# A change to a kernel

A Trainium2 kernel in raw Bass. Each change is traced through the code before it is run; then its result is given, and at the end why.

## The inputs

From the reference program:

~~~python
kernel_name = 'mk_adaln_d2_jaxref_r8_4572e6'
~~~

The reference program's inputs, by name, type and shape:

~~~text
L0_attn_x: float32 [2, 1024, 128]
L0_attn_W_r: float32 [128, 128]
L0_attn_b_r: float32 [128]
L0_attn_W_k: float32 [128, 128]
L0_attn_b_k: float32 [128]
L0_attn_W_v: float32 [128, 128]
L0_attn_b_v: float32 [128]
L0_attn_W_td: float32 [128, 128]
L0_attn_b_td: float32 [128]
L0_attn_global_decay: float32 [128]
L0_ffn_wqkv: float32 [2, 128, 1536]
L0_ffn_q_scale: float32 [2, 64]
L0_ffn_k_scale: float32 [2, 64]
L0_ffn_wo: float32 [2, 512, 128]
L0_ffn_ln_g: float32 [2, 128]
L0_ffn_ln_b: float32 [2, 128]
L0_ffn_w1: float32 [2, 128, 682]
L0_ffn_b1: float32 [2, 682]
L0_ffn_w2: float32 [2, 341, 128]
L0_ffn_b2: float32 [2, 128]
L0_c: float32 [2, 128]
L0_wmod: float32 [128, 768]
L1_attn_nu_log: float32 [64]
L1_attn_theta_log: float32 [64]
L1_attn_gamma_log: float32 [64]
L1_attn_B_re: float32 [64, 128]
L1_attn_B_im: float32 [64, 128]
L1_attn_C_re: float32 [128, 64]
L1_attn_C_im: float32 [128, 64]
L1_attn_D: float32 [128, 128]
L1_ffn_router_w: float32 [8, 128]
L1_ffn_router_bias: float32 [8]
L1_ffn_sw1: float32 [128, 256]
L1_ffn_sw3: float32 [128, 256]
L1_ffn_sw2: float32 [256, 128]
L1_ffn_ew1: float32 [8, 128, 128]
L1_ffn_ew2: float32 [8, 128, 128]
L1_c: float32 [2, 128]
L1_wmod: float32 [128, 768]
~~~

## The kernel

This version passes the check below. Parts that the changes do not touch are left out, as marked.

~~~python
from contextlib import ExitStack
import numpy as np
import concourse.bass as bass
from concourse import mybir
F32 = mybir.dt.float32
BF16 = mybir.dt.bfloat16
I32 = mybir.dt.int32
ALU = mybir.AluOpType
ACT = mybir.ActivationFunctionType
AX = mybir.AxisListType
P = 128
B, T = 2, 1024
NTOK = B * T
NT = NTOK // P
GW = 512
NG = NTOK // GW
GPB = NG // B
TPG = GW // P
LAYERS = 2
H, DH = 8, 64
W = 64
INNER = H * DH
HID = 341
HCH = [(0, 128), (128, 128), (256, 85)]
NE = 8
SEQ = 16
NCH = T // SEQ
PASSES = 4
EPS = 1e-5
TWO_PI = 6.283185
V_BR, V_BK, V_BV, V_BTD, V_GD = range(5)
V_LNG, V_LNB, V_B2 = 5, 7, 9
V_B1 = 11
V_C = 23
V_NU, V_TH, V_GAM, V_SGN = 27, 28, 29, 30
NV = 31
SA, CA, GA, SB, CB, GB = range(6)
class Steps:
    def __init__(self, eng, sem):
        self.eng, self.sem, self.base, self.n = eng, sem, 0, 0
    def did(self, ins):
        ins.then_inc(self.sem, 1)
        self.n += 1
    def sync(self):
        self.eng.wait_ge(self.sem, self.base + self.n)
    def one(self, ins):
        self.did(ins)
        self.sync()
    def enter(self, i, per):
        self.start, self.per = self.base + self.n, per
        self.base, self.n = self.start + i * per, 0
    def leave(self, times):
        assert self.n == self.per, (self.n, self.per)
        self.base, self.n = self.start + times * self.per, 0
def program(nc, a, out):
    with ExitStack() as ctx:
        def sb(name, shape, dt=F32):
            return ctx.enter_context(nc.sbuf_tensor(name, shape, dt))
        def ps(name, shape):
            return ctx.enter_context(nc.psum_tensor(name, shape, F32))
        def sem(name):
            return ctx.enter_context(nc.semaphore(name))
# ... lines 63 to 78 left out
        before = sb("before", [P, NE, NE])
        ropeb = sb("ropeb", [P, NT // B, 4, DH])
        qks = sb("qks", [P, 2, 2, DH])
        rope = sb("rope", [P, NT, 4, DH])
        half = sb("half", [P, 16])
        mod = sb("mod", [P, 2, 6, 2])
# ... lines 85 to 88 left out
        zero = sb("zero", [P, 1])
        zeros = sb("zeros", [P, P])
        zeros2 = sb("zeros2", [P, 4])
        x_cm = sb("x_cm", [P, NTOK])
# ... lines 93 to 122 left out
        pT = sb("pT", [P, H, P])
        vAB = sb("vAB", [P, 2, 2, H * (DH + 1)])
        vA, vB = (vAB[:, k, :, :].rearrange("p u (h d) -> p u h d", h=H) for k in range(2))
        ph = vAB[:, :, :, :].rearrange("p k u n -> p (k u n)")[:, 0:B * (T + 1)].rearrange("p (b t) -> p b t", b=B)
        orc = sb("orc", [P, H])
# ... lines 128 to 134 left out
        cnti = sb("cnti", [1, 8], I32)
        cntf = sb("cntf", [1, 8])
        psQK = ps("psQK", [P, 2, GW])
        psS = ps("psS", [P, 2, GW])
        psO = ps("psO", [P, 2, GW])
        psT0 = ps("psT0", [P, GW])
        psT1 = ps("psT1", [P, GW])
        names = """ld_x ld_ew ld_c ld_wr ld_wa ld_wq ld_wl ld_lru ld_moe ld_out st_out
            init silu_c mod_mm mod_fin mod_sc
            ln_t1 ln_var ln_rstd ln_norm ln_t2 ln_out
            xT_fill xT_evac
            kv_mm ek_ready gek_ready ekv_ready sb_ready den_ready r_mm r_ready rcp_ready quot_ready cur_ready x_mixed
            dve dve_b act_own pool_own fallback fallback_b rope_ready tabs_phase tabs_ready z_ready hsA_ready
            staged qk_mm sq_done ssq_done rope_ab rope_c rn_ready q_ready k_ready
            v_fill v_evac qT_fill qT_evac kT_fill kT_evac pT_fill pT_evac oT_fill oT_evac
            s_done negmax p_ready pv_done va_up va_low o_norm
            wo_done zmid hsM_ready g_mm a_mm gelu_done hg_done w2_done
            bu_mm bu_half lru_g lru_m1 lru_m2 lru_a y_done xmid_ready
            rt_mm sig_done pairs_ready better_ready comb_ready sh_mm sh_act sh_h ey_done eh_mm eh_act ey_used acc_done
            gb_mm gb_ready fx_t out_ready""".split()
        s = {n: sem(n) for n in names}
        block = ctx.enter_context(nc.Block())
        def gsl(g):
            return slice(g * GW, (g + 1) * GW)
        def bof(g):
            return g // GPB
        def ln_no(stage, g):
            return stage * NG + g
        def stat_bank(n):
            if n >= 4 * NG:
                bank = psS[:, 1, :] if late_kind(n) else psT0[:, :]
            elif n in (2 * NG, 3 * NG):
                bank = psQK[:, 1, :]
            else:
                bank = psS[:, 0, :] if n // NG == 1 and n % 2 else psT0[:, :]
            return bank.rearrange("p (n d) -> p n d", n=TPG)
        def stat_flat(n):
            return stat_bank(n).rearrange("p n d -> p (n d)")
        def w2_bank(l, g):
            return psT0[:, :] if g >= NG - 2 and l + 1 < LAYERS else psQK[:, 1, :]
        def out_bank(n):
            return psO[:, 1, :] if n >= 4 * NG and late_kind(n) else psT1[:, :]
        late_order = [(0, 0), (0, 1)]
        for g in range(NG + 1):
            late_order += [(k, h) for k, h in ((1, g - 1), (0, g + 2)) if 0 <= h < NG and (k or h > 1)]
        def late_ln(kind, g):
            return 4 * NG + late_order.index((kind, g))
        def late_kind(n):
            return late_order[n - 4 * NG][0] if n < 6 * NG - 1 else 0
        def bank_before(n):
            if n < 4 * NG + 2:
                return n
            return max([k + 1 for k in range(4 * NG, n) if late_kind(k) == late_kind(n)], default=4 * NG)
        def passed(l, i):
            return l * (NT - 1) + i + 1
        def tile(i):
            return slice(i * P, (i + 1) * P) if isinstance(i, int) else bass.ds(i * P, P)
        def some(count):
            return not (isinstance(count, int) and count <= 0)
        UNR = 3
        sg = sq[:, 0:P].rearrange("p (n e) -> p n e", n=NT)
        sel = sq[:, P:2 * P].rearrange("p (n e) -> p n e", n=NT)
        comb = sq[:, 2 * P:3 * P].rearrange("p (n e) -> p n e", n=NT)
        den = sq[:, 3 * P:3 * P + NT]
        big4 = ra[:, :].rearrange("p (n e j) -> p n e j", n=NT, e=NE)
        big5 = rb[:, :].rearrange("p (n e j) -> p n e j", n=NT, e=NE)
        sh4 = [P, NT, NE, NE]
        @block.sync
        def _(sp):
            xr = a["x"].rearrange("b t d -> (b t) d").rearrange("(n p) d -> p n d", p=P)
            for g in range(NG):
                sp.dma_start(xt[:, g * TPG:(g + 1) * TPG, :], xr[:, g * TPG:(g + 1) * TPG, :]).then_inc(s["ld_x"], 16)
            sp.dma_start(wrkv[:, :, :], a["wrkv"]).then_inc(s["ld_wr"], 16)
            sp.dma_start(tvec, a["tvec"].to_broadcast([P, T])).then_inc(s["ld_lru"], 16)
            sp.dma_start(wlru[:, :, :], a["wlru"]).then_inc(s["ld_lru"], 16)
            sp.dma_start(identb[:, :], a["identb"]).then_inc(s["ld_wa"], 16)
            sp.dma_start(ropeb[:, :, :, :], a["rope"]).then_inc(s["ld_wa"], 16)
            sp.dma_start(masks[:, :, :], a["masks"]).then_inc(s["ld_wa"], 16)
            sp.dma_start(qks[:, :, :, :], a["qks"].to_broadcast([P, 2, 2, DH])).then_inc(s["ld_wa"], 16)
            for l in range(LAYERS):
                if l:
                    sp.wait_ge(s["v_fill"], NT * l)
                sp.dma_start(wqkv[:, :], a["wqkv"][l]).then_inc(s["ld_wq"], 16)
                if l:
                    sp.wait_ge(s["z_ready"], NG * l)
                sp.dma_start(wo[:, :, :], a["wo"][l].rearrange("(c p) n -> p c n", p=P)).then_inc(s["ld_wl"], 16)
                sp.dma_start(w1[:, :], a["w1"][l]).then_inc(s["ld_wl"], 16)
                sp.dma_start(w2[:, 0:2, :], a["w2"][l, 0:256, :].rearrange("(c p) n -> p c n", p=P)).then_inc(s["ld_wl"], 16)
                sp.dma_start(w2[0:HID - 256, 2, :], a["w2"][l, 256:HID, :]).then_inc(s["ld_wl"], 16)
                if l == 0:
                    for dst, name in ((wsh[:, :, :], "wsh"), (wsh2[:, :, :], "wsh2"), (wrt[:, :], "wrt"),
                                      (before[:, :, :], "before")):
                        sp.dma_start(dst, a[name]).then_inc(s["ld_moe"], 16)
                    sp.dma_start(rbias[:, :], a["rbias"].to_broadcast([P, NE])).then_inc(s["ld_moe"], 16)
                    sp.wait_ge(s["x_mixed"], NG)
                    sp.dma_start(ew1, a["ew1"]).then_inc(s["ld_ew"], 16)
                    sp.dma_start(ew2, a["ew2"]).then_inc(s["ld_ew"], 16)
            outr = out.rearrange("b t d -> (b t) d").rearrange("(n p) d -> p n d", p=P)
            for g in range(NG):
                sp.wait_ge(s["out_ready"], TPG * (g + 1))
                sp.dma_start(outr[:, g * TPG:(g + 1) * TPG, :], big[:, 4, gsl(g)].rearrange("p (n d) -> p n d", n=TPG)).then_inc(s["st_out"], 16)
            sp.wait_ge(s["st_out"], 16 * NG)
        @block.scalar
        def _(act):
            act.dma_start(ident[:, :], a["ident"]).then_inc(s["ld_c"], 16)
            act.dma_start(vec[:, :], a["vec"]).then_inc(s["ld_c"], 16)
            act.dma_start(wmod[:, :, :], a["wmod"]).then_inc(s["ld_c"], 16)
            own = Steps(act, s["act_own"])
            act.wait_ge(s["ld_c"], 48)
            act.activation(silc[:, :], vec[:, V_C:V_C + 4], ACT.Silu).then_inc(s["silu_c"], 1)
            def ln_norm(n, src=None):
                act.wait_ge(s["ln_rstd"], n + 1)
                if n >= 2:
                    act.wait_ge(s["ln_t2"], n - 1)
                src = stat_bank(n) if src is None else src
                for k in range(TPG):
                    act.activation(lnx[:, n % 2, k, :], src[:, k, :], ACT.Identity, bias=nmr[:, n % 2, k:k + 1],
                                   scale=rst[:, n % 2, k:k + 1]).then_inc(s["ln_norm"], 1)
            def ln_out(n, dst, scale, bias):
                act.wait_ge(s["ln_t2"], n + 1)
                act.activation(dst, out_bank(n), ACT.Identity, bias=bias, scale=scale).then_inc(s["ln_out"], 1)
            def mixer_norm(g):
                ln_norm(ln_no(0, g), xt[:, g * TPG:(g + 1) * TPG, :])
            def mixer_out(g):
                act.wait_ge(s["xT_fill"], g + 1)
                act.activation(x_cm[:, gsl(g)], psT0[:, :], ACT.Copy).then_inc(s["xT_evac"], 1)
                if g == 0:
                    act.wait_ge(s["mod_sc"], 1)
                b = bof(g)
                ln_out(ln_no(0, g), hsA[:, gsl(g)], mod[:, 0, CA, b:b + 1], mod[:, 0, SA, b:b + 1])
# ... lines 265 to 277 left out
            for g in range(NG):
                act.wait_ge(s["r_mm"], g + 1)
                own.one(act.activation(rsg[:, gsl(g)], psQK[:, g % 2, :], ACT.Sigmoid, bias=vec[:, V_BR:V_BR + 1]))
                act.activation(rsg[:, gsl(g)], rsg[:, gsl(g)], ACT.Copy, scale=20.0).then_inc(s["r_ready"], 1)
            def squares(n, part):
                act.wait_ge(s["qk_mm"], 2 * n + part + 1)
                if some(n):
                    act.wait_ge(s["ssq_done"], 2 * n - 1 + part)
                act.activation(sq[:, part * INNER:(part + 1) * INNER], psQK[:, part, :], ACT.Square).then_inc(s["sq_done"], 1)
            def stack_out(g):
                b = bof(g)
                ln_out(ln_no(1, g), z[:, gsl(g)], mod[:, 0, CB, b:b + 1], mod[:, 0, SB, b:b + 1])
            act.wait_ge(s["tabs_phase"], 1)
            act.activation(tcos, tcos, ACT.Sin, scale=TWO_PI).then_inc(s["tabs_ready"], 1)
            act.activation(tsin[:, :], tsin[:, :], ACT.Sin, scale=sc[:, 8:9]).then_inc(s["tabs_ready"], 1)
            ln_norm(ln_no(1, 0))
            for g in range(NG):
                stack_out(g)
                if g + 1 < NG:
                    ln_norm(ln_no(1, g + 1))
                if g == 1:
                    squares(0, 0)
                    squares(0, 1)
            def four(bank):
                return bank[:, :].rearrange("p (c t) -> p c t", c=4)
            def v_copy(l, i, u):
                n = l * NT + i
                act.wait_ge(s["v_fill"], n + 1)
                src = psT1[:, :].rearrange("p (h d) -> p h d", h=H)
                if some(i - 1):
                    act.wait_ge(s["va_up"], passed(l, i - 2))
                act.activation(vB[:, u, :, 0:DH], src, ACT.Copy).then_inc(s["v_evac"], 1)
            def v_low(n, u):
                act.wait_ge(s["v_evac"], n + 1)
                act.activation(vA[0:64, u, :, 0:DH], vB[0:64, u, :, 0:DH], ACT.Copy).then_inc(s["va_low"], 1)
            def qk_copy(n, u):
                act.wait_ge(s["qT_fill"], n + 1)
                qd = qTp[:, :, :].rearrange("p (c e) t -> p c e t", e=2)
                for e in range(2):
                    r = slice(64 * e, 64 * e + 64)
                    act.activation(qd[r, :, e, :], four(psT0)[r], ACT.Copy).then_inc(s["qT_evac"], 1)
                act.wait_ge(s["kT_fill"], n + 1)
                act.activation(kT2[:, :, u::2, :], psT1[:, :].rearrange("p (c w t) -> p c w t", c=4, w=2),
                               ACT.Copy).then_inc(s["kT_evac"], 1)
            def exps(n, hb):
                act.wait_ge(s["negmax"], 2 * n + hb + 1)
                for h in range(4 * hb, 4 * hb + 4):
                    act.activation(prob[:, h, :], psS[:, hb, (h % 4) * P:(h % 4 + 1) * P], ACT.Exp,
                                   bias=nmx[:, h:h + 1]).then_inc(s["p_ready"], 1)
            def attn_body(l, i, u, left=2):
                n = l * NT + i
                exps(n, 1)
                act.wait_ge(s["pT_fill"], 2 * n + 1)
                act.activation(pT[:, 0:4, :], four(psT1), ACT.Copy).then_inc(s["pT_evac"], 1)
                if left > 1:
                    squares(n + 2, 0)
                act.wait_ge(s["pT_fill"], 2 * n + 2)
                act.activation(pT[:, 4:8, :], four(psT0), ACT.Copy).then_inc(s["pT_evac"], 1)
                if left > 1:
                    squares(n + 2, 1)
                if left:
                    v_copy(l, i + 1, 1 - u)
                    qk_copy(n + 1, 1 - u)
                    v_low(n + 1, 1 - u)
                    exps(n + 1, 0)
                if left == 0:
                    ln_norm(ln_no(2 + l, 0))
                act.wait_ge(s["oT_fill"], n + 1)
                act.activation(oT[:, :, tile(i)], four(psT0), ACT.Copy).then_inc(s["oT_evac"], 1)
            def mlp_ln_out(l, g):
                ln_out(ln_no(2 + l, g), hn[:, g % 2, :], vec[:, V_LNG + l:V_LNG + l + 1], vec[:, V_LNB + l:V_LNB + l + 1])
            def mlp_gelus(l, g):
                for j, (o, m) in enumerate(HCH):
                    if j == 1 and g + 1 < NG:
                        ln_norm(ln_no(2 + l, g + 1))
                    elif j == 1 and l + 1 == LAYERS:
                        ln_norm(late_ln(0, 0))
                    k = (l * NG + g) * 3 + j
                    act.wait_ge(s["g_mm"], k + 1)
                    if k >= 2:
                        act.wait_ge(s["hg_done"], k - 1)
                    c = V_B1 + 6 * l + 3 + j
                    act.activation(gel[0:m, k % 2, :], psS[0:m, k % 2, :], ACT.Gelu, bias=vec[0:m, c:c + 1]).then_inc(s["gelu_done"], 1)
            for l in range(LAYERS):
                n = l * NT
                v_copy(l, 0, 0)
                squares(n + 1, 0)
                squares(n + 1, 1)
                qk_copy(n, 0)
                v_low(n, 0)
                exps(n, 0)
                attn_body(l, 0, 0)
                attn_body(l, 1, 1)
                with act.Fori(1, NT // 2 - 1) as r:
                    attn_body(l, 2 * r, 0)
                    attn_body(l, 2 * r + 1, 1)
                attn_body(l, NT - 2, 0, 1)
                attn_body(l, NT - 1, 1, 0)
                mlp_ln_out(l, 0)
                for g in range(NG):
                    if g == NG - 1 and l + 1 < LAYERS:
                        squares((l + 1) * NT, 0)
                        squares((l + 1) * NT, 1)
                    mlp_gelus(l, g)
                    if g + 1 < NG:
                        mlp_ln_out(l, g + 1)
            def lru_out(g):
                b = bof(g)
                ln_out(late_ln(0, g), hn[:, g % 2, :], mod[:, 1, CA, b:b + 1], mod[:, 1, SA, b:b + 1])
            def expert_out(g):
                b = bof(g)
                ln_out(late_ln(1, g), hsA[:, gsl(g)], mod[:, 1, CB, b:b + 1], mod[:, 1, SB, b:b + 1])
            def shared_silu(k):
                act.wait_ge(s["sh_mm"], 2 * k + 1)
                if k >= 2:
                    act.wait_ge(s["sh_h"], k - 1)
                act.activation(gel[:, k % 2, :], psS[:, k % 2, :], ACT.Silu).then_inc(s["sh_act"], 1)
# ... lines 395 to 423 left out
        def _(pool):
            own = Steps(pool, s["pool_own"])
            pool.memset(zeros[:, :], 0.0).then_inc(s["init"], 1)
            pool.memset(half[:, :], -0.5).then_inc(s["init"], 1)
            pool.memset(kT2[:, :, :, :], 0.0).then_inc(s["init"], 1)
            pool.memset(qTp[:, :, :], 0.0).then_inc(s["init"], 1)
            pool.wait_ge(s["init"], 4)
            def copy(dst, src):
                return pool.tensor_scalar(dst, src, 1.0, 0.0, ALU.mult, ALU.add)
            def alone(k):
                pool.tensor_tensor(zeros2[:, k:k + 1], zeros[:, 0:1], zeros[:, 1:2], ALU.add)
            def ln_rstd(n):
                pool.wait_ge(s["ln_var"], n + 1)
                if n >= 2:
                    pool.wait_ge(s["ln_norm"], TPG * (n - 1))
                own.one(pool.tensor_tensor(rst[:, n % 2, :], mv[:, n % 2, :, 1], half[:, 0:TPG], ALU.pow))
                pool.tensor_tensor(nmr[:, n % 2, :], nmean[:, n % 2, :], rst[:, n % 2, :], ALU.mult).then_inc(s["ln_rstd"], 1)
            def rope_tables(l):
                for b in range(B):
                    for c in range(4):
# ... lines 444 to 446 left out
                        if c % 2 == 0:
                            i = pool.tensor_tensor(dst, src, scl.unsqueeze(1).to_broadcast([P, 8, DH]), ALU.mult)
                        else:
                            r = scl.rearrange("p (a d) -> p a d", a=2)[:, ::-1, :]
                            i = pool.tensor_tensor(dst.rearrange("p n (a d) -> p n a d", a=2),
                                                   src.rearrange("p n (a d) -> p n a d", a=2),
                                                   r.unsqueeze(1).to_broadcast([P, 8, 2, DH // 2]), ALU.mult)
                        i.then_inc(s["rope_ready"], 1)
            pool.wait_ge(s["ld_c"], 48)
# ... lines 456 to 471 left out
            def quotient(g):
                c = gsl(g)
                pool.wait_ge(s["rcp_ready"], g + 1)
                pool.tensor_tensor(ekv[:, c], ekv[:, c], gek[:, c], ALU.mult).then_inc(s["quot_ready"], 1)
            def current(g):
                c = gsl(g)
                pool.wait_ge(s["quot_ready"], g + 1)
                pool.wait_ge(s["r_ready"], g + 1)
                pool.tensor_tensor(ekv[:, c], ekv[:, c], rsg[:, c], ALU.mult).then_inc(s["cur_ready"], 1)
# ... lines 481 to 496 left out
            CH = float(np.round(C1 * 4096 * 4) / (4096 * 4))
            CL = C1 - CH
            MAGIC = 1.5 * 2 ** 23
            th = sc[:, 5:6]
            def ts(dst, src, s1, s2, o0, o1):
                own.one(pool.tensor_scalar(dst, src, s1, s2, o0, o1))
            def tt(dst, x0, x1, op):
                own.one(pool.tensor_tensor(dst, x0, x1, op))
# ... lines 505 to 532 left out
            def stage(l, i, u):
                n = l * NT + i
                if some(i - 1):
                    pool.wait_ge(s["v_fill"], n - 1)
                alone(u)
                pool.tensor_tensor(hst[:, u, :], hsA[:, tile(i)], zeros[:, :], ALU.add).then_inc(s["staged"], 1)
            for g in range(NG):
                ln_rstd(ln_no(1, g))
# ... lines 541 to 544 left out
            pool.wait_ge(s["x_mixed"], NG)
            pool.memset(vAB[:, :, :, :].rearrange("p k u (h d) -> p (k u h) d", h=H)[:, :, DH:], 1.0).then_inc(s["init"], 1)
            pool.wait_ge(s["init"], 5)
            def heads(x, part):
                return x[:, part * INNER:(part + 1) * INNER].rearrange("p (h d) -> p h d", h=H)
            def rope_sum(n, part):
                r = slice(part * INNER, (part + 1) * INNER)
                pool.wait_ge(s["rope_ab"], 4 * n + 2 * part + 2)
                pool.tensor_tensor(ra[:, r], ra[:, r], rb[:, r], ALU.add).then_inc(s["rope_c"], 1)
            def k_normed(n):
                pool.wait_ge(s["rope_c"], 2 * n + 2)
                pool.wait_ge(s["rn_ready"], n + 1)
                if some(n):
                    pool.wait_ge(s["kT_fill"], n)
                pool.tensor_tensor(heads(qkn, 1), heads(ra, 1), nw[:, 0, 8:16].unsqueeze(2).to_broadcast([P, H, DH]),
                                   ALU.mult).then_inc(s["k_ready"], 1)
            def pool_body(l, i, u, left=2):
                n = l * NT + i
                if left > 1:
                    stage(l, i + 2, u)
                if left:
                    rope_sum(n + 1, 0)
                    pool.wait_ge(s["rope_c"], 2 * n + 3)
                    pool.wait_ge(s["v_evac"], n + 1)
                    if some(n):
                        pool.wait_ge(s["pv_done"], n)
                    pool.tensor_tensor(vA[64:128, 1 - u, :, 0:DH], vB[64:128, u, :, 0:DH],
                                       zeros[64:128, 0:1].unsqueeze(2).to_broadcast([64, H, DH]), ALU.add).then_inc(s["va_up"], 1)
                    pool.wait_ge(s["va_up"], passed(l, i))
                    rope_sum(n + 1, 1)
                    k_normed(n + 1)
            for l in range(LAYERS):
                n = l * NT
                if l:
                    pool.wait_ge(s["hsA_ready"], 2 * NG * l + 2)
                    stage(l, 0, 0)
                    stage(l, 1, 1)
                for part in range(2):
                    rope_sum(n, part)
                k_normed(n)
                pool.wait_ge(s["hsA_ready"], 2 * NG * (l + 1))
                pool_body(l, 0, 0)
                pool_body(l, 1, 1)
                with pool.Fori(1, NT // 2 - 1) as r:
# ... lines 589 to 612 left out
            pool.wait_ge(s["pairs_ready"], 2)
            own.one(pool.tensor_tensor(big4, big4, before[:, :, :].unsqueeze(1).to_broadcast(sh4), ALU.mult))
            pool.tensor_tensor(big4, big4, big5, ALU.add).then_inc(s["better_ready"], 1)
        @block.vector
        def _(dve):
            own = Steps(dve, s["dve"])
            def ln_stats(n, src):
                if n >= 2:
                    dve.wait_ge(s["ln_norm"], TPG * (n - 1))
                for k in range(TPG):
                    own.did(dve.bn_stats(st6[:, k, :], src[:, k, :]))
                own.sync()
                for k in range(TPG):
                    own.did(dve.bn_aggr(mv[:, n % 2, k, :], st6[:, k, :]))
                own.sync()
                own.did(dve.tensor_scalar(nmean[:, n % 2, :], mv[:, n % 2, :, 0], -1.0, None, ALU.mult))
                dve.tensor_scalar(mv[:, n % 2, :, 1], mv[:, n % 2, :, 1], EPS, None, ALU.add).then_inc(s["ln_var"], 1)
# ... lines 630 to 635 left out
            def modulation(k):
                dve.wait_ge(s["mod_mm"], k + 1)
                own.one(dve.tensor_copy(mod[:, k, :, :], psQK[:, k, 0:12].rearrange("p (k n) -> p k n", k=6)))
                own.did(dve.tensor_scalar(mod[:, k, CA::3, :], mod[:, k, CA::3, :], 1.0, None, ALU.add))
                gk = mod[:, k, GA::3, :]
                sgn, mag = modt[:, 0, :, :], modt[:, 1, :, :]
                own.did(dve.tensor_scalar(sgn, gk, 0.0, 2.0, ALU.is_ge, ALU.mult))
                own.one(dve.scalar_tensor_tensor(out=mag, in0=gk, scalar=-1.0, in1=gk, op0=ALU.mult, op1=ALU.max))
                own.one(dve.tensor_scalar(sgn, sgn, -1.0, None, ALU.add))
                own.one(dve.scalar_tensor_tensor(out=gk, in0=mag, scalar=0.25, in1=sgn, op0=ALU.max, op1=ALU.mult))
                dve.tensor_copy(zero[:, 0:1], mod[:, k, 0, 0:1]).then_inc(s["mod_fin"], 1)
            modulation(0)
            def ln(n):
                dve.wait_ge(s["ln_t1"], n - NG + 1)
                ln_stats(n, stat_bank(n))
            for g in range(2, NG):
                ln_stats(ln_no(0, g), xt[:, g * TPG:(g + 1) * TPG, :])
            for g in range(NG):
# ... lines 654 to 658 left out
                dve.wait_ge(s["ekv_ready"], g + 1)
                td = sc[:, 0:1].to_broadcast([P, GW])
                last = g * GW - 1
                first = g % GPB == 0
# ... lines 663 to 674 left out
            def at(j):
                return ph[:, :, j:j + SEQ * (NCH - 1) + 1:SEQ]
            both = [own, Steps(dve, s["dve_b"])]
            both[1].did(dve.memset(vst[:, 1, :], 0.0))
            def membrane_pass(steps):
                for j in range(SEQ):
                    for b in range(B):
                        steps[b].sync()
                        steps[b].did(dve.scalar_tensor_tensor(out=vst[:, b, :], in0=at(j)[:, b, :], scalar=-0.3,
                                                              in1=cur[:, b, :, j], op0=ALU.mult, op1=ALU.add))
                    for b in range(B):
                        steps[b].sync()
                        steps[b].did(dve.scalar_tensor_tensor(out=at(j + 1)[:, b, :], in0=at(j)[:, b, :], scalar=-1.0,
                                                              in1=vst[:, b, :], op0=ALU.is_lt, op1=ALU.subtract))
# ... lines 689 to 700 left out
            def checked_pass(steps):
# ... lines 702 to 713 left out
                one(dve.tensor_copy(cnti[0:1, 0:1], cntf[0:1, 4:5]))
                return dve.value_load(cnti[0:1, 0:1], min_val=0, max_val=P * B * NCH)
            changed = checked_pass(both)
            with dve.If(changed != 0):
# ... lines 718 to 729 left out
            def add_spikes(g):
                b, o = bof(g), (g % GPB) * GW
                own.one(dve.tensor_scalar(ekv[:, gsl(g)], ph[:, b, 1 + o:1 + o + GW], -1.0, mod[:, 0, GA, b:b + 1],
                                          ALU.is_lt, ALU.mult))
                dve.wait_ge(s["xT_evac"], g + 1)
                dve.tensor_tensor(x_cm[:, gsl(g)], x_cm[:, gsl(g)], ekv[:, gsl(g)], ALU.add).then_inc(s["x_mixed"], 1)
# ... lines 736 to 742 left out
            def shifted(dst, src, g, name):
                o = g * GW
                dve.tensor_copy(dst[0:64, o:o + GW], src[0:64, o:o + GW]).then_inc(s[name], 1)
                w = GW - (g % GPB == GPB - 1)
                dve.tensor_copy(dst[64:128, o + 1:o + 1 + w], src[64:128, o:o + w]).then_inc(s[name], 1)
# ... lines 748 to 752 left out
            def heads(x):
                return x.rearrange("p (h d) -> p h d", h=H)
            def rope_product(n, slot, part, c):
                r = slice(part * INNER, (part + 1) * INNER)
                dve.wait_ge(s["sq_done"], 2 * n + part + 1)
                if some(n):
                    dve.wait_ge(s[("q_ready", "k_ready")[part]], n)
                if c == 0:
                    i = dve.tensor_tensor(heads(ra[:, r]), heads(psQK[:, part, :]),
                                          rope[:, slot, 2 * part, :].unsqueeze(1).to_broadcast([P, H, DH]), ALU.mult)
                else:
                    i = dve.tensor_tensor(rb[:, r].rearrange("p (h a d) -> p h a d", h=H, a=2),
                                          psQK[:, part, :].rearrange("p (h a d) -> p h a d", h=H, a=2)[:, :, ::-1, :],
                                          rope[:, slot, 2 * part + 1, :].rearrange("p (a d) -> p a d", a=2).unsqueeze(1)
                                          .to_broadcast([P, H, 2, DH // 2]), ALU.mult)
                i.then_inc(s["rope_ab"], 1)
# ... lines 769 to 796 left out
            def first_newton(n):
                newton(n, 0)
                newton(n, 1)
            def norm_rest(n, slot, between):
# ... lines 801 to 809 left out
                dve.wait_ge(s["rn_ready"], n + 1)
                dve.wait_ge(s["rope_c"], 2 * n + 1)
                if some(n):
                    dve.wait_ge(s["qT_fill"], n)
                dve.tensor_tensor(heads(qkn[:, 0:INNER]), heads(ra[:, 0:INNER]),
                                  nw[:, 0, 0:8].unsqueeze(2).to_broadcast([P, H, DH]), ALU.mult).then_inc(s["q_ready"], 1)
            for g in range(NG):
                if g == 2:
# ... lines 818 to 823 left out
            NORM_STEPS = 4 + 3 * UNR - 1
            def mid(l, g):
                n = l * NG + g
                dve.wait_ge(s["wo_done"], n + 1)
                dve.tensor_tensor(z[:, gsl(g)], z[:, gsl(g)], psQK[:, 0, :], ALU.add).then_inc(s["zmid"], 1)
                dve.wait_ge(s["zmid"], n + 1)
                shifted(hsM, z, g, "hsM_ready")
            def attn_body(l, i, left=2):
                n = l * NT + i
                def negmax(hb):
                    dve.wait_ge(s["s_done"], 2 * n + hb + 1)
                    dve.tensor_reduce(nmx[:, 4 * hb:4 * hb + 4], psS[:, hb, :].rearrange("p (h k) -> p h k", h=4),
                                      AX.X, ALU.max, negate=True).then_inc(s["negmax"], 1)
                negmax(0)
                if left:
                    norm_rest(n + 1, i + 1, lambda: negmax(1))
                else:
                    negmax(1)
                    ln(ln_no(2 + l, 0))
                if left == 1:
                    mid(l, 0)
                if left > 1:
                    norm_first(n + 2, i + 2)
                ov = psO[:, :, 0:4 * (DH + 1)].rearrange("p b (h d) -> p b h d", h=4)
                dve.wait_ge(s["pv_done"], n + 1)
                own.did(dve.reciprocal(orc[:, :].rearrange("p (b h) -> p b h", b=2), ov[:, :, :, DH]))
                if left > 1:
                    newton(n + 2, 0)
                own.sync()
                if some(n):
                    dve.wait_ge(s["oT_fill"], n)
                dve.tensor_tensor(osb[:, :].rearrange("p (b h d) -> p b h d", b=2, h=4), ov[:, :, :, 0:DH],
                                  orc[:, :].rearrange("p (b h) -> p b h", b=2).unsqueeze(3).to_broadcast([P, 2, 4, DH]),
                                  ALU.mult).then_inc(s["o_norm"], 1)
                if left > 1:
                    newton(n + 2, 1)
# ... lines 860 to 917 left out
            for g in range(NG):
# ... lines 919 to 931 left out
                last = g * GW - 1
                dve.tensor_tensor_scan(z[:, gsl(g)], sc[:, 7:8].to_broadcast([P, GW]), ra[:, 0:GW],
                                       0.0 if g % GPB == 0 else z[:, last:last + 1], ALU.mult, ALU.add).then_inc(s["lru_g"], 1)
                dve.wait_ge(s["lru_g"], g + 1)
# ... lines 936 to 944 left out
            def compare_scores():
                dve.wait_ge(s["sig_done"], 1)
                dve.wait_ge(s["gb_mm"], 2)
                own.did(dve.tensor_copy(osb[:, 0:2 * P], psQK[:, 1, P:3 * P]))
                own.one(dve.tensor_tensor(sel, sg, rbias[:, :].unsqueeze(1).to_broadcast([P, NT, NE]), ALU.add))
                for pairs, op in ((big4, ALU.is_equal), (big5, ALU.is_gt)):
                    dve.tensor_tensor(pairs, sel.unsqueeze(2).to_broadcast(sh4), sel.unsqueeze(3).to_broadcast(sh4),
                                      op).then_inc(s["pairs_ready"], 1)
            def weigh_experts():
# ... lines 954 to 964 left out
                own.did(dve.tensor_scalar(dn3, dn2, -0.5, 0.5, ALU.mult, ALU.add))
                own.one(dve.tensor_tensor(comb, comb, den.unsqueeze(2).to_broadcast([P, NT, NE]), ALU.mult))
                own.one(dve.tensor_tensor(sel, sel, dn3.unsqueeze(2).to_broadcast([P, NT, NE]), ALU.mult))
                dve.tensor_tensor(comb, comb, sel, ALU.add).then_inc(s["comb_ready"], 1)
                dve.wait_ge(s["comb_ready"], 1)
# ... lines 970 to 985 left out
            for g in range(NG):
# ... lines 987 to 1000 left out
                own.one(dve.tensor_tensor(acc[:, g * TPG:(g + 1) * TPG, :], acc[:, g * TPG:(g + 1) * TPG, :],
                                          osb[:, bof(g) * P:(bof(g) + 1) * P].unsqueeze(1).to_broadcast([P, TPG, P]), ALU.mult))
                dve.wait_ge(s["fx_t"], g + 1)
                i = dve.tensor_tensor(big[:, 4, gsl(g)], big[:, 4, gsl(g)], (psT0, psT1)[g % 2][:, :], ALU.add)
                i.then_inc(s["out_ready"], TPG)
        @block.tensor
        def _(pe):
            mm = pe.matmul
            def four(dst, src):
                for k in range(TPG):
                    i = pe.transpose(dst[:, k * P:(k + 1) * P], src(k), ident[:, :])
                return i
            def ln_t1(n, src):
                if n > 2 * NG:
                    pe.wait_ge(s["ln_norm"], TPG * bank_before(n))
                four(stat_flat(n), lambda k: src[:, k * P:(k + 1) * P]).then_inc(s["ln_t1"], 1)
            def ln_t2(n):
                pe.wait_ge(s["ln_norm"], TPG * (n + 1))
                if n:
                    pe.wait_ge(s["ln_out"], bank_before(n))
                four(out_bank(n), lambda k: lnx[:, n % 2, k, :]).then_inc(s["ln_t2"], 1)
            pe.wait_ge(s["ld_c"], 48)
            pe.wait_ge(s["ld_x"], 16 * NG)
            def mixer_turn(g):
                if g:
                    pe.wait_ge(s["xT_evac"], g)
                four(psT0, lambda k: xt[:, g * TPG + k, :]).then_inc(s["xT_fill"], 1)
            def receptance(g):
                if g >= 2:
                    pe.wait_ge(s["r_ready"], g - 1)
                pe.wait_ge(s["mod_fin"], min(g, 1) + 1)
                mm(psQK[:, g % 2, :], wrkv[:, 0, :], hsA[:, gsl(g)], start=True, stop=True).then_inc(s["r_mm"], 1)
            mixer_turn(0)
            pe.wait_ge(s["silu_c"], 1)
            def modulation(k):
                for j in range(6):
                    i = mm(psQK[:, k, j * 2:j * 2 + 2], wmod[:, k, j * P:(j + 1) * P],
                           silc[:, 2 * k:2 * k + 2], start=True, stop=True)
                i.then_inc(s["mod_mm"], 1)
# ... lines 1040 to 1057 left out
            def proj_qk(n, u, part):
                pe.wait_ge(s["staged"], n + 1)
                if some(n):
                    pe.wait_ge(s["rope_ab"], 4 * n - 2 + 2 * part)
                    pe.wait_ge(s["sq_done"], 2 * n - 1 + part)
                mm(psQK[:, part, :], hst[:, u, :], wqkv[:, part * INNER:(part + 1) * INNER], start=True,
                   stop=True).then_inc(s["qk_mm"], 1)
            def keep_clock(times, bank):
                for _ in range(times):
                    mm(bank, identb[:, :], masks[:, 0:4, :], start=True, stop=True)
# ... lines 1068 to 1086 left out
            def proj_v(n, u, first=False):
                if not first:
                    pe.wait_ge(s["pT_evac"], 2 * n - 1)
                mm(psT1[:, :], hst[:, u, :], wqkv[:, 2 * INNER:3 * INNER], start=True, stop=True).then_inc(s["v_fill"], 1)
            def turn_qk(n, first=False):
                pe.wait_ge(s["q_ready"], n + 1)
                if not first:
                    pe.wait_ge(s["pT_evac"], 2 * n)
                four(psT0, lambda k: qkn[:, k * P:(k + 1) * P]).then_inc(s["qT_fill"], 1)
                pe.wait_ge(s["k_ready"], n + 1)
                pe.wait_ge(s["v_evac"], n + 1)
                four(psT1, lambda k: qkn[:, INNER + k * P:INNER + (k + 1) * P]).then_inc(s["kT_fill"], 1)
            def scores(n, i, u):
                pe.wait_ge(s["qT_evac"], 2 * n + 2)
                pe.wait_ge(s["kT_evac"], n + 1)
                for hb in range(2):
                    mm(psS[:, hb, :], identb[:, :], masks[:, i, :].unsqueeze(1).to_broadcast([P, 4, P]), start=True, stop=False,
                       skip_group_check=True)
                    for h in range(4 * hb, 4 * hb + 4):
                        c = slice((h % 4) * P, (h % 4 + 1) * P)
                        kA = kT2[:, h // 2, 1:3, :] if u else kT2[:, h // 2, 0::3, :]
                        mm(psS[0:64, hb, c], qTp[:, h, 0:64], kA, start=False, stop=True, skip_group_check=True)
                        j = mm(psS[64:128, hb, c], qTp[:, h, 64:128], kT2[:, h // 2, u::2, :], start=False, stop=True,
                               skip_group_check=True)
                    j.then_inc(s["s_done"], 1)
            def out_proj(l, g):
                if g:
                    pe.wait_ge(s["zmid"], l * NG + g)
                for c in range(4):
                    i = mm(psQK[:, 0, :], wo[:, c, :], oT[:, c, gsl(g)], start=(c == 0), stop=(c == 3))
                i.then_inc(s["wo_done"], 1)
            def turn(l, g):
                pe.wait_ge(s["hsM_ready"], 2 * (l * NG + g + 1))
                ln_t1(ln_no(2 + l, g), hsM[:, gsl(g)])
            def attn_body(l, i, u, left=2):
                n = l * NT + i
                if left > 1:
                    proj_qk(n + 2, u, 0)
                if left == 1:
                    pe.wait_ge(s["ld_wl"], 16 * 4 * (l + 1))
                    pe.wait_ge(s["rope_ab"], 4 * NT * (l + 1) - 2)
                    out_proj(l, 0)
                if left == 0:
                    pe.wait_ge(s["rope_ab"], 4 * NT * (l + 1))
                    turn(l, 0)
                pe.wait_ge(s["p_ready"], 8 * n + 4)
                pe.wait_ge(s["kT_evac"], n + 1)
                four(psT1, lambda k: prob[:, k, :]).then_inc(s["pT_fill"], 1)
                if left > 1:
                    proj_qk(n + 2, u, 1)
                pe.wait_ge(s["p_ready"], 8 * n + 8)
                if some(n):
                    pe.wait_ge(s["oT_evac"], n)
                four(psT0, lambda k: prob[:, 4 + k, :]).then_inc(s["pT_fill"], 1)
                if left == 0:
                    out_proj(l, 1)
                if left:
                    proj_v(n + 1, 1 - u)
                    turn_qk(n + 1)
                if some(i):
                    pe.wait_ge(s["va_up"], passed(l, i - 1))
                if some(n):
                    pe.wait_ge(s["o_norm"], n)
                pe.wait_ge(s["pT_evac"], 2 * n + 2)
                pe.wait_ge(s["va_low"], n + 1)
                for w in range(2):
                    for h in range(H):
                        j = mm(psO[64 * w:64 * w + 64, h // 4, (h % 4) * (DH + 1):(h % 4 + 1) * (DH + 1)],
                               pT[:, h, 64 * w:64 * w + 64], (vA, vB)[w][:, u, h, :], start=True, stop=True)
                j.then_inc(s["pv_done"], 1)
                if left:
                    scores(n + 1, i + 1, 1 - u)
                    pe.wait_ge(s["qT_evac"], 2 * n + 4)
                else:
                    pe.wait_ge(s["pT_evac"], 2 * n + 2)
                    keep_clock(4, psS[:, 0, :])
                pe.wait_ge(s["o_norm"], n + 1)
                four(psT0, lambda k: osb[:, k * P:(k + 1) * P]).then_inc(s["oT_fill"], 1)
            def late_t1(kind, g):
                if kind == 0:
                    pe.wait_ge(s["x_mixed"], NG + g + 1)
                else:
                    pe.wait_ge(s["xmid_ready"], g + 1)
                ln_t1(late_ln(kind, g), x_cm[:, gsl(g)])
            for l in range(LAYERS):
                n = l * NT
                pe.wait_ge(s["ln_out"], ln_no(1 + l, NG - 1) + 1)
                proj_v(n, 0, True)
                proj_qk(n + 1, 1, 0)
                proj_qk(n + 1, 1, 1)
                if l:
                    pe.wait_ge(s["z_ready"], NG * l)
                turn_qk(n, True)
                scores(n, 0, 0)
                attn_body(l, 0, 0)
                attn_body(l, 1, 1)
                with pe.Fori(1, NT // 2 - 1) as r:
                    attn_body(l, 2 * r, 0)
                    attn_body(l, 2 * r + 1, 1)
                attn_body(l, NT - 2, 0, 1)
                attn_body(l, NT - 1, 1, 0)
                keep_clock(3, psS[:, 0, :])
                pe.wait_ge(s["oT_evac"], NT * (l + 1))
                ln_t2(ln_no(2 + l, 0))
                turn(l, 1)
                for g in range(NG):
                    n = l * NG + g
                    if g == NG - 1 and l + 1 < LAYERS:
                        pe.wait_ge(s["ld_wq"], 16 * (l + 2))
                        pe.wait_ge(s["zmid"], n + 1)
                        pe.wait_ge(s["z_ready"], n - 1)
                        proj_qk((l + 1) * NT, 0, 0)
                        proj_qk((l + 1) * NT, 0, 1)
                    elif g == NG - 1:
                        late_t1(0, 0)
                    pe.wait_ge(s["ln_out"], ln_no(2 + l, g) + 1)
# ... lines 1203 to 1230 left out
            def router(g):
                pe.wait_ge(s["ln_out"], late_ln(1, g) + 1)
                for n in range(g * TPG, (g + 1) * TPG):
                    i = mm(psQK[:, 1, n * NE:(n + 1) * NE], hsA[:, n * P:(n + 1) * P], wrt[:, :], start=True, stop=True)
                i.then_inc(s["rt_mm"], 1)
            pe.wait_ge(s["ld_moe"], 16 * 5)
            pe.wait_ge(s["z_ready"], NG * LAYERS)
            for b in range(B):
                mm(psQK[:, 1, (b + 1) * P:(b + 2) * P], mod[:, 1, GB, b:b + 1].to_broadcast([P, P]), ident[:, :], start=True,
                   stop=True).then_inc(s["gb_mm"], 1)
            for g in range(NG + 1):
# ... lines 1242 to 1265 left out
            def shared_up(k):
                g, j = divmod(k, 2)
                if k >= 2:
                    pe.wait_ge(s["sh_act"], k - 1)
                    pe.wait_ge(s["sh_h"], k - 1)
                mm(psS[:, k % 2, :], wsh[:, 0, j * P:(j + 1) * P], hsA[:, gsl(g)], start=True, stop=True).then_inc(s["sh_mm"], 1)
                mm(psO[:, k % 2, :], wsh[:, 1, j * P:(j + 1) * P], hsA[:, gsl(g)], start=True, stop=True).then_inc(s["sh_mm"], 1)
            def expert_up(k):
                g, e = divmod(k, NE)
                if k >= 2:
                    pe.wait_ge(s["eh_act"], k - 1)
                mm(psQK[:, k % 2, :], ew1[:, e, :], hsA[:, gsl(g)], start=True, stop=True).then_inc(s["eh_mm"], 1)
# ... lines 1278 to 1316 left out
def shape_constants():
# ... lines 1318 to 1321 left out
    off = (q < key) | (q > key + W)
    masks = np.zeros((P, NT, P), np.float32)
    for n in range(NT):
        none = off | ((key < 0) if n % (NT // B) == 0 else False)
        masks[:, n, :] = np.where(none, -1e30, 0.0)
    half_idx = np.arange(0, DH, 2, dtype=np.float32)
    inv = (1.0 / np.float32(10000.0) ** (half_idx / np.float32(DH))).astype(np.float32)
    t = np.arange(T, dtype=np.float32)
    fr = t[:, None] * inv[None, :]
    fr = np.concatenate([fr, fr], -1).astype(np.float32)
    base = ((half_idx + np.float32(0.4 * DH)) / np.float32(1.4 * DH)).astype(np.float32)
    power = ((t - T // 2) / np.float32(W // 2)).astype(np.float32)
    scl = base[None, :].astype(np.float64) ** power[:, None].astype(np.float64)
    scl = np.concatenate([scl, scl], -1)
    sign = np.where(np.arange(DH) < DH // 2, -1.0, 1.0)
    cos, sin = np.cos(fr.astype(np.float64)), np.sin(fr.astype(np.float64)) * sign
    tab = np.stack([cos * scl * 8.0, sin * scl * 8.0, cos / scl, sin / scl], 1)
    rope = tab.reshape(T // P, P, 4, DH).transpose(1, 0, 2, 3).astype(np.float32)
    before = np.broadcast_to((np.arange(NE)[None, :] < np.arange(NE)[:, None]).astype(np.float32), (P, NE, NE))
    return {
        "ident": np.eye(P, dtype=np.float32), "identb": np.eye(P).astype(bf), "masks": masks.astype(bf),
        "rope": np.ascontiguousarray(rope), "before": np.ascontiguousarray(before),
        "tvec": np.arange(T, dtype=np.float32)[None, :],
    }
def layout(i):
    def pad(v):
        return np.concatenate([v, np.zeros(P - v.shape[0], np.float32)])
    def col(n):
        return np.asarray(i[n])
    cols = [col("L0_attn_b_r"), col("L0_attn_b_k"), col("L0_attn_b_v"), col("L0_attn_b_td"), col("L0_attn_global_decay")]
    cols += [*col("L0_ffn_ln_g"), *col("L0_ffn_ln_b"), *col("L0_ffn_b2")]
# ... lines 1353 to 1380 left out
def kernel(**inputs):
    import concourse.bacc as _bacc
    from concourse.bass_utils import run_bass_kernel_spmd as _run
    nc = _bacc.Bacc("TRN2", target_bir_lowering=False, num_devices=1)
    arrays = layout(inputs)
    args = {n: nc.dram_tensor(f"in_{n}", v.shape, mybir.dt.from_np(v.dtype), kind="ExternalInput").ap() for n, v in arrays.items()}
    out = nc.dram_tensor("out_0", (B, T, P), F32, kind="ExternalOutput").ap()
    program(nc, args, out)
    r = _run(nc, [{f"in_{n}": v for n, v in arrays.items()}], core_ids=[0])
    return r.results[0]["out_0"]
~~~

## The check

Each version is built for the chip and then run in the instruction-level simulator with its race detector on. The run must end, and the outputs must be finite and agree with the reference within bounds. A version can fail by a data race, a semaphore race, a deadlock, NaN or inf, wrong values, a read of memory that it has not written, or a refusal by the build. The simulator fills memory that was never written with NaN and refuses most reads of bytes that still belong to an earlier tile.

## Change 1, to the kernel above

~~~diff
--- before.py
+++ after.py
@@ -229,6 +229,15 @@
                     sp.wait_ge(s["x_mixed"], NG)
                     sp.dma_start(ew1, a["ew1"]).then_inc(s["ld_ew"], 16)
                     sp.dma_start(ew2, a["ew2"]).then_inc(s["ld_ew"], 16)
+                    sp.wait_ge(s["init"], 5)
+                for i in range(NT):
+                    n, u = l * NT + i, i % 2
+                    sp.wait_ge(s["v_evac"], n + 1)
+                    sp.dma_start(vA[0:64, u, :, :], vB[0:64, u, :, :]).then_inc(s["va_low"], 16)
+                    if i + 1 < NT:
+                        if n:
+                            sp.wait_ge(s["pv_done"], n)
+                        sp.dma_start(vA[64:128, 1 - u, :, :], vB[64:128, u, :, :]).then_inc(s["va_up"], 16)
             outr = out.rearrange("b t d -> (b t) d").rearrange("(n p) d -> p n d", p=P)
             for g in range(NG):
                 sp.wait_ge(s["out_ready"], TPG * (g + 1))
@@ -305,11 +314,9 @@
                 act.wait_ge(s["v_fill"], n + 1)
                 src = psT1[:, :].rearrange("p (h d) -> p h d", h=H)
                 if some(i - 1):
-                    act.wait_ge(s["va_up"], passed(l, i - 2))
+                    act.wait_ge(s["va_up"], 16 * passed(l, i - 2))
+                    act.wait_ge(s["va_low"], 16 * (n - 1))
                 act.activation(vB[:, u, :, 0:DH], src, ACT.Copy).then_inc(s["v_evac"], 1)
-            def v_low(n, u):
-                act.wait_ge(s["v_evac"], n + 1)
-                act.activation(vA[0:64, u, :, 0:DH], vB[0:64, u, :, 0:DH], ACT.Copy).then_inc(s["va_low"], 1)
             def qk_copy(n, u):
                 act.wait_ge(s["qT_fill"], n + 1)
                 qd = qTp[:, :, :].rearrange("p (c e) t -> p c e t", e=2)
@@ -338,7 +345,6 @@
                 if left:
                     v_copy(l, i + 1, 1 - u)
                     qk_copy(n + 1, 1 - u)
-                    v_low(n + 1, 1 - u)
                     exps(n + 1, 0)
                 if left == 0:
                     ln_norm(ln_no(2 + l, 0))
@@ -364,7 +370,6 @@
                 squares(n + 1, 0)
                 squares(n + 1, 1)
                 qk_copy(n, 0)
-                v_low(n, 0)
                 exps(n, 0)
                 attn_body(l, 0, 0)
                 attn_body(l, 1, 1)
@@ -564,13 +569,6 @@
                     stage(l, i + 2, u)
                 if left:
                     rope_sum(n + 1, 0)
-                    pool.wait_ge(s["rope_c"], 2 * n + 3)
-                    pool.wait_ge(s["v_evac"], n + 1)
-                    if some(n):
-                        pool.wait_ge(s["pv_done"], n)
-                    pool.tensor_tensor(vA[64:128, 1 - u, :, 0:DH], vB[64:128, u, :, 0:DH],
-                                       zeros[64:128, 0:1].unsqueeze(2).to_broadcast([64, H, DH]), ALU.add).then_inc(s["va_up"], 1)
-                    pool.wait_ge(s["va_up"], passed(l, i))
                     rope_sum(n + 1, 1)
                     k_normed(n + 1)
             for l in range(LAYERS):
@@ -1144,11 +1142,11 @@
                     proj_v(n + 1, 1 - u)
                     turn_qk(n + 1)
                 if some(i):
-                    pe.wait_ge(s["va_up"], passed(l, i - 1))
+                    pe.wait_ge(s["va_up"], 16 * passed(l, i - 1))
                 if some(n):
                     pe.wait_ge(s["o_norm"], n)
                 pe.wait_ge(s["pT_evac"], 2 * n + 2)
-                pe.wait_ge(s["va_low"], n + 1)
+                pe.wait_ge(s["va_low"], 16 * (n + 1))
                 for w in range(2):
                     for h in range(H):
                         j = mm(psO[64 * w:64 * w + 64, h // 4, (h % 4) * (DH + 1):(h % 4 + 1) * (DH + 1)],
~~~

### Trace

**Step 1. The hunks in order.**
- SP stream: adds `sp.wait_ge(s["init"], 5)` for layer 0, then per layer a loop over 16 tiles. It waits on `v_evac` and `pv_done`, issues one DMA vB→vA for rows 0:64 (`va_low`, +16) and, for 15 tiles, one for rows 64:128 (`va_up`, +16).
- ACT `v_copy`: the `va_up` threshold is scaled by 16, a `va_low` wait is added, and `v_low` is deleted.
- ACT `attn_body` and the layer prologue: the two calls of `v_low` are removed.
- Pool `pool_body`: removes the vA upper copy with its waits on `rope_c`, `v_evac`, `pv_done` and `va_up`.
- PE `attn_body`: the thresholds on `va_up` and `va_low` are scaled by 16.

**Step 2. Shapes and legality of the DMAs.** `vA[0:64, u, :, :]` is 64 partitions by 8 by 65 fp32, and `vB[0:64, u, :, :]` has the same shape. Dim 0 is the partition on both sides, neither operand is in PSUM, and the dtype is equal, so no cast is asked for on the SP queue. The upper copy uses partitions 64:128 on both sides. Nothing here is refused.

**Step 3. Who writes the bytes read, column DH included?** The old copies moved `0:DH`; the new ones move all 65 columns. Column 64 of vB comes from Pool's `memset(... [:, :, DH:], 1.0)`, the fifth `init` increment. SP waits `init` >= 5 first, so the ones are there and the ones land on ones in vA. Columns 0:64 come from `v_copy`, covered by `sp.wait_ge(s["v_evac"], n + 1)`. That memset itself follows `x_mixed` >= NG, so the `ph` alias of vAB is finished. Closed.

**Step 4. Does the SP order deadlock?** Layer 0's weights, `ew1` and `ew2` are issued before the loop. The tile loop then needs `v_evac` up to 16 and `pv_done` up to 14, all produced from those weights. `wqkv[1]` is now issued after the loop; it waits `v_fill` >= 16, and PE needs `ld_wq` >= 32 only at g == 3 of layer 0's MLP. `wo[1]` waits `z_ready` >= 4, which that MLP yields. Layer 1's loop follows; its tile 0 also needs `z_ready` >= 4 on PE through `turn_qk`. No cycle appears.

**Step 5. Counts.** `va_low` gets one DMA per tile: after tile n it is 16(n+1), matching PE's `16 * (n + 1)`. `va_up` gets 15 per layer, and `passed(l, i)` = 15l + i + 1; for l=1, i=1 PE waits 16·passed(1,0) = 256, the sixteenth upper DMA. The totals 512 and 480 are consistent.

**Step 6. Overwrites of vA and vB.** Lower copy n writes slot n%2, last read by PV n-2. It follows `v_evac` n+1, which follows `proj_v(n)` on PE, issued after PV n-2; the Trainium skill, "TensorE: Matmul & The Clock Gate", says matmuls complete in program order. Upper copy n writes slot 1-u, last read by PV n-1, and SP waits `pv_done` >= n. For vB, `v_copy` of tile n waits `va_up` for index i-2 and `va_low` >= 16(n-1), meaning lower copies 0..n-2. At i = 0 and 1 of layer 1 these waits are skipped. Lower copies 14 and 15 and upper copy 14 were awaited by PE before PV 14 and PV 15, which precede `proj_v(16)`. The counts cover the right copies, provided a threshold proves that the named DMA has landed.

**Step 7. Does a threshold prove that?** Every DMA on a stream shares one semaphore. The question is whether two DMAs on `va_low` can be in flight with an intermediate wait outstanding. First trip:
- SP: `v_evac` >= 1, issue low 0 (`va_low` +16). With n = 0 no `pv_done` wait, issue up 0.
- SP then waits `v_evac` >= 2. That comes from `v_copy(0, 1, 1)`: `some(0)` is false, so it waits only `v_fill` >= 2.
- `v_fill` 2 is `proj_v(1)` in PE's `attn_body(0, 0, 0)`, which stands before `pe.wait_ge(s["va_low"], 16 * (n + 1))`. It needs `pT_evac` >= 1, which needs scores and exps of tile 0, none of which wait on `va_low`.
- So SP may issue low 1 while low 0 has not landed, and PE then waits `va_low` >= 16.

No line orders the completion of low 0 before the issue of low 1. The Trainium skill, "DMA: Bandwidth & Descriptors", says that each DMA's increment arrives as separate per-engine increments, that completion is not FIFO per issuing engine, and that with two DMAs in flight on one semaphore a wait can pass before the earlier one has landed. Here the +1s of low 0 and of low 1 can together make 16 while part of `vA[0:64, 0]` is unwritten. PV 0 would then read it.

**Step 8. A middle trip.** Does the added `va_low` wait in `v_copy` close this later? Tile n = 5: `v_copy` waits `va_low` >= 64, meaning lows 0..3. Low 4 may be open when `v_evac` reaches 6 and low 5 is issued. PE waits `va_low` >= 80 in `attn_body` of tile 4, after `proj_v(5)`. Lows 4 and 5 both feed that wait. The wait trails by one DMA too many, so the ambiguity recurs inside a layer.

**Step 9. The same on `va_up`.** Upper copy i+1 needs `v_evac` n+2, whose `v_copy` waits uppers up to i-1, and `pv_done` n+1, where PV n waits uppers up to i-1. Upper i can thus be open when i+1 is issued. `16 * passed(l, i)` in `v_copy` and in PE can be met by a mix of both.

**Step 10. Pool after the removal.** `rope_sum(n + 1, 0)` and `rope_sum(n + 1, 1)` are now neighbours. They touch different halves of `ra` and `rb`, and each waits `rope_ab` itself. `k_normed` still waits `rope_c` for both, so Pool's read of `ra` after its own write is still ordered by a semaphore wait. `stage` keeps its own `v_fill` wait. No fault there.

**Step 11. Last trip.** Tile 15 of a layer issues only the lower copy. PE's wait 16·16 in layer 0 sums all lower DMAs issued so far, since low 16 waits for layer 1's first `v_evac`. That wait is sound, but the earlier ones are not.

**Step 12. Weighing.** Shapes, counts, deadlock and the `init` order all hold. The fault is intermediate waits on `va_low` and `va_up` that increments of different DMAs can meet, present structurally from tile 0 on. Data read early by PV would be its consequence, and ranks after it. The forecast is a semaphore race, first at PE's `va_low` >= 16 with low 0 and low 1 outstanding, or at the matching `va_up` wait.

Verdict before the run: it fails with a semaphore race (chance of passing: 7 in 100).

### Result

The version failed with a semaphore race.

~~~text
SemaphoreRace: PE (I-4594) waits for semaphore $171 va_low >= 16, which can be met by SP (I-78) (incremented it to 16) and also by SP (I-81) (incremented it to 32): on hardware the wait may pass after either.
~~~

## Trying a fix

Step 7 found it: PE's `va_low` >= 16 is low 0's wait, I-78 and I-81 are low 0 and low 1; step 9 has the twin on `va_up`. SP must await each stream's previous DMA before issuing the next, which serves every waiter.

~~~diff
--- before.py
+++ after.py
@@ -234,8 +234,11 @@
                     n, u = l * NT + i, i % 2
                     sp.wait_ge(s["v_evac"], n + 1)
+                    if n:
+                        sp.wait_ge(s["va_low"], 16 * n)
                     sp.dma_start(vA[0:64, u, :, :], vB[0:64, u, :, :]).then_inc(s["va_low"], 16)
                     if i + 1 < NT:
                         if n:
                             sp.wait_ge(s["pv_done"], n)
+                            sp.wait_ge(s["va_up"], 16 * (passed(l, i) - 1))
                         sp.dma_start(vA[64:128, 1 - u, :, :], vB[64:128, u, :, :]).then_inc(s["va_up"], 16)
             outr = out.rearrange("b t d -> (b t) d").rearrange("(n p) d -> p n d", p=P)
~~~

Low n now leaves only after `va_low` reaches 16n, and each upper copy only after all earlier uppers; at n = 16 that is 16·15 = 240. An uncounted increment is therefore ordered after the counted ones. SP awaits only DMAs it has already issued, so no cycle arises. The remaining risk is a second fault hidden so far, for instance in Pool's shortened stream or in left-out lines; the printed orders of `vA` and `vB` hold. Chance of passing: 88 in 100.

The patched version passed the check.

The pass confirms both streams under this check; the version was not run on a chip, and no run tested the two added waits apart. The patch cures the fault and gives up the overlap of consecutive copies on one stream, and of later copies behind an SP wait. "SP must await" is too strong: separate semaphores per slot, with thresholds recounted, could serve as well.

## Why change 1 failed

The rule comes from the Trainium skill on DMA: a DMA's 16 arrives as separate engine increments, so two unfinished DMAs on one semaphore can fill a threshold together. An increment that the wait did not count is harmless once it is ordered after the wait, or after the increments that the wait counted. In the passing kernel ACT and Pool copied, adding 1 per instruction, and Pool waited on `va_up` after each copy.

A chip could be harmed too: stale reads were observed on trn2 in one test program with a shared semaphore.

The trace in hindsight. The forecast was right, and step 7 decided it; step 9 found the twin on `va_up`, which the message does not report and the patched version also orders. Step 4 errs in "its tile 0 also needs `z_ready` >= 4 on PE through `turn_qk`": SP's tile 0 in layer 1 waits `v_evac` >= 17 and `pv_done` >= 16, and `proj_v(n, 0, True)` stands before PE's `z_ready` wait. Step 4 also rests on left-out lines for what raises `z_ready`. The counts 64, 80, 256, 480 and 512 recompute. The patched version's pass settles the deadlock doubt for the kept loop order with the added waits.

To carry over. When compute copies become DMAs, check for each intermediate wait whether the next DMA on that semaphore can be issued before the awaited one has landed; rescaling thresholds by 16 does not order them.
